# A change to a kernel

A Trainium2 kernel in raw Bass. Each change is traced through the code before it is run; then its result is given, and at the end why.

## The inputs

From the reference program:

~~~python
kernel_name = 'mk_xattn_ffn_d2_seqx_r4_3f2755'
~~~

The reference program's inputs, by name, type and shape:

~~~text
x: float32 [16, 128, 512]
ctx_2048: float32 [16, 128, 512]
L0_xattn_w_in: float32 [384, 128]
L0_xattn_b_in: float32 [384]
L0_xattn_w_out: float32 [128, 128]
L0_xattn_b_out: float32 [128]
L0_xattn_w_ct: float32 [128, 128]
L0_xattn_b_ct: float32 [128]
L0_ffn_weight1: bfloat16 [1408, 512]
L0_ffn_weight2: bfloat16 [1408, 512]
L0_ffn_weight3: bfloat16 [512, 1408]
L1_xattn_wq: float32 [512, 512]
L1_xattn_bq: float32 [512]
L1_xattn_wkv: float32 [1024, 512]
L1_xattn_bkv: float32 [1024]
L1_xattn_wp: float32 [512, 512]
L1_xattn_bp: float32 [512]
L1_ffn_gate_w: float32 [32, 512]
L1_ffn_bias: float32 [32]
L1_ffn_w_gate: float32 [32, 256, 512]
L1_ffn_w_up: float32 [32, 256, 512]
L1_ffn_w_down: float32 [32, 512, 256]
L1_ffn_sg: float32 [256, 512]
L1_ffn_su: float32 [256, 512]
L1_ffn_sd: float32 [512, 256]
~~~

## The kernel

This version passes the check below. Parts that the changes do not touch are left out, as marked.

~~~python
# ... lines 1 to 3 stand in the diff
ALU = mybir.AluOpType
ACT = mybir.ActivationFunctionType
AX = mybir.AxisListType
F32 = mybir.dt.float32
F16 = mybir.dt.float16
BF16 = mybir.dt.bfloat16
U32 = mybir.dt.uint32
P = 128
NB, S, D = 16, 128, 512
EPS = 1e-5
H0, D0 = 8, 16
H1, D1 = 16, 32
BAND = 64
WIN = P + 2 * BAND
QT = D // P
# ... lines 19 to 23 left out
WCOL = 3 * FF * D // P
NBLK = WCOL // BLK
MBLK = FF * D // BLK
SBP = MBLK // BLK // 2
CH = 512
NCH = WCOL // CH
NLV = 15
NE, TOPK = 32, 6
# ... lines 32 to 34 left out
LIMIT = 10.0
RND = 1.5 * 2.0 ** 23
LEVELS = [-1.0, -0.6953125, -0.5234375, -0.39453125, -0.28515625, -0.1845703125, -0.09130859375, 0.0,
# ... lines 38 to 43 stand in the diff
def phase_layer0_attention(nc, T, I):
    ctx = ExitStack()
    sb = lambda n, s, d: ctx.enter_context(nc.sbuf_tensor(n, s, d))
    T["used"] = []
    dma_sem = lambda n: T["ctx"].enter_context(nc.semaphore(n))
    def sem(n):
        T["used"].append(ctx.enter_context(nc.semaphore(n)))
        return T["used"][-1]
    x, wn = T["x"], T["wn"]
    ident, identb = T["ident"], T["identb"]
# ... lines 54 to 56 left out
    bias = sb("bias0", [P, 5], F32)
    bv_row = sb("bv_row", [P, P], F32)
    mask = sb("band_mask", [P, 2, WIN], BF16)
    stats = sb("stats", [P, NB, 6], F32)
    mv = sb("mv", [P, NB, 2], F32)
    std = sb("std", [P, NB, 1], F32)
    rstd = sb("rstd", [P, NB, 1], F32)
    xn = sb("xn", [P, 2, D], F32)
    parts = sb("qk_parts", [P, 2, 3, D], BF16)
    resid = sb("qk_resid", [P, 2, D], F32)
    qst = sb("q_stack", [P, 2, H0, D + 2 * BAND], BF16)
    kst = sb("k_stack", [P, 2, H0, D], BF16)
    va = sb("v_ones", [P, 2, QT, H0, 2 * D0], F32)
    mx = sb("row_max", [P, 2, 4 * QT], F32)
    mparts = sb("max_parts", [16, 2, P], BF16)
    pt = sb("probs_t", [P, 8, 2 * WIN], F32)
    oc = sb("o_cols", [P, D], F32)
    rs = sb("o_recip", [P, 16], F32)
    on = sb("o_rows", [P, QT, H0 * D0], F32)
# ... lines 76 to 79 left out
    sc1 = sb("absmax", [P, NBLK], BF16)
    rsc1 = sb("absmax_recip", [P, NBLK], F32)
    rep = sb("block_scale", [P, NBLK], BF16)
# ... lines 83 to 87 left out
    qf = sb("sc_qf", [SBP, 3, 2], BF16)
    rqf = sb("sc_rqf", [SBP, 3, 2], F32)
    scb = sb("sc_bf", [SBP, 3, 2, BLK], BF16)
# ... lines 91 to 96 stand in the diff
    O = ctx.enter_context(nc.psum_tensor("ps_o", [P, D], F32))
    NF = ctx.enter_context(nc.psum_tensor("ps_nf4", [P, CH], F32))
    G = [ctx.enter_context(nc.psum_tensor(f"ps_g{k}", [P, D], F32)) for k in range(2)]
# ... lines 100 to 109 left out
    s_mr = [dma_sem("a_max_rd0"), dma_sem("a_max_rd1")]
    s_ctx = [dma_sem("a_ctx0"), dma_sem("a_ctx1")]
    s_c, s_cx, s_ko, s_sc = sem("a_const"), sem("a_const_pool"), sem("a_k_ones"), sem("a_sc")
# ... lines 113 to 118 stand in the diff
    s_vp, s_v = sem("a_v_proj"), sem("a_v")
    s_smax, s_mx, s_mT, s_mp = sem("a_smax"), sem("a_max"), sem("a_max_t"), sem("a_max_parts")
    s_s, s_e, s_pv = sem("a_scores"), sem("a_exp"), sem("a_pv")
# ... lines 122 to 124 left out
    def ge(e, s, v):
        if not isinstance(v, int) or v > 0:
            e.wait_ge(s, v)
# ... lines 128 to 133 left out
        for b in range(2):
            body(NB // 2 - 1, NB - 2 + b, b, False, True, b == 1)
    def chunk_cols(qt):
# ... lines 137 to 148 stand in the diff
    mag = [blocked(rises[:, 0:MCOL]), blocked(rises[:, MCOL:2 * MCOL]), blocked(probs[:, 0:MCOL])]
    with nc.Block() as block:
        @block.sync
        def _(sp):
            sp.dma_start(w_in[:], I["w_in_t"].rearrange("e (c o) -> e c o", c=3)).then_inc(s_w, 16)
            sp.dma_start(x[:, 0:4, :], I["x"][0:4].rearrange("b s d -> s b d")).then_inc(s_x[0], 16)
            sp.dma_start(bias[:, 0:3], I["b_in"]).then_inc(s_w, 16)
            sp.dma_start(bias[:, 3:4], I["b_out"]).then_inc(s_w, 16)
            sp.dma_start(bias[:, 4:5], I["b_ct"]).then_inc(s_w, 16)
            sp.dma_start(bv_row[:], row(I["b_in_row"][2 * P:3 * P])).then_inc(s_w, 16)
# ... lines 159 to 167 left out
            def load_stack(i, b, g, n):
                sp.wait_ge(s_pw[b], n)
                for s, (a, c) in enumerate([(0, 0), (0, 1), (1, 0), (1, 1), (0, 2), (2, 0)]):
                    for src, part, dst in ((0, a, qst[16 * s:16 * s + 16, b, 4 * g:4 * g + 4, BAND:BAND + D]),
                                           (1, c, kst[16 * s:16 * s + 16, b, 4 * g:4 * g + 4, :])):
                        sp.dma_start(dst, dr_parts[b][src, 64 * g:64 * g + 64, part, :].rearrange("(h d) t -> d h t", d=D0)).then_inc(s_ld[g], 16)
# ... lines 174 to 199 left out
        def _(pool):
            for m in (ident, identb):
                pool.memset(m[:], 0.0).then_inc(s_cx, 1)
            pool.memset(mask[:], 0.0).then_inc(s_cx, 1)
            pool.wait_ge(s_cx, 3)
            for m in (ident, identb):
                pool.affine_select(out=m[:], in_=m[:], compare_op=ALU.not_equal, fill=1.0, base=0,
                                   pattern=[[-1, P]], channel_multiplier=1).then_inc(s_cx, 1)
            pool.affine_select(out=mask[:], in_=mask[:], compare_op=ALU.is_ge, fill=NEG, base=0,
                               pattern=[[0, 2], [1, WIN]], channel_multiplier=-1).then_inc(s_cx, 1)
            pool.wait_ge(s_cx, 6)
            pool.affine_select(out=mask[:], in_=mask[:], compare_op=ALU.is_ge, fill=NEG, base=2 * BAND,
                               pattern=[[0, 2], [-1, WIN]], channel_multiplier=1).then_inc(s_cx, 1)
# ... lines 213 to 222 left out
            for m, nb in blocks:
                pool.dma_start(dr_sc[m].rearrange("(t p n) -> p t n", p=P, n=nb),
                               sc1[:, m * 88:(m + 1) * 88].rearrange("p (t n) -> p t n", n=nb)).then_inc(s_scw, 16)
# ... lines 226 to 232 left out
            for m, nb in blocks:
                pool.dma_start(rep[:, m * 88:(m + 1) * 88].rearrange("p (t n) -> p t n", n=nb),
                               dr_rep[m].rearrange("(t p n) -> p t n", p=P, n=nb)).then_inc(s_repr, 16)
        @block.scalar
        def _(act):
# ... lines 238 to 241 left out
            act.activation(std[:, 0:FIRST], mv[:, 0:FIRST, 1:2], ACT.Sqrt, bias=T["eps"][:, 0:1]).then_inc(s_std, 1)
            def first_part(i, b, k):
                act.wait_ge(s_proj, 2 * i + 1 + k)
                if k == 0 and (not isinstance(i, int) or i > 0):
                    act.wait_ge(s_pw[1 - b], (8 * (i - b) + 16) if b else 8 * i)
                act.activation(parts[:, k, 0, :], G[k][:], ACT.Identity, bias=bias[:, k:k + 1]).then_inc(s_p1, 1)
# ... lines 248 to 253 stand in the diff
                act.activation(pt[:, c, :], SP[c % 2][:].rearrange("p a w -> p (a w)"), ACT.Exp, scale=D0 ** -0.5).then_inc(s_e, 1)
            def o_copy(u, g):
                act.wait_ge(s_pv, 2 * u + 2)
                ge(act, s_oT, u)
                act.activation(oc[:], O[:], ACT.Copy).then_inc(s_oc, 1)
            def ot_copy(i):
                act.wait_ge(s_ob, i + 1)
                ge(act, s_op, i)
                act.activation(ot[:], G[1][:], ACT.Copy).then_inc(s_otc, 1)
            def relu(i):
                act.wait_ge(s_op, i + 1)
                ge(act, s_y, i)
                act.activation(ro[:], G[0][:], ACT.Relu, bias=bias[:, 3:4]).then_inc(s_ro, 1)
            for i in range(2):
                for k in range(2):
                    first_part(i, i, k)
                if i == 1:
                    act.wait_ge(s_mv, NB)
                    act.activation(std[:, FIRST:NB], mv[:, FIRST:NB, 1:2], ACT.Sqrt, bias=T["eps"][:, 0:1]).then_inc(s_std, 1)
                for k in range(2):
                    second_part(i, k)
                for m in ((0,), (1, 2))[i]:
                    act.wait_ge(s_wn[m], 16)
# ... lines 277 to 285 stand in the diff
                        first_part(i + 2, b, c - 2)
                    if c in (4, 5) and not last:
# ... lines 288 to 293 stand in the diff
                        o_copy(2 * i, 0)
                    if c == 4 and not first:
                        relu(i - 1)
# ... lines 297 to 302 stand in the diff
            pe.wait_ge(s_w, 16 * 7)
            pe.wait_ge(s_cx, 7)
            pe.wait_ge(s_c, 3)
            def proj(i, b, k):
                if k == 0:
                    pe.wait_ge(s_xn, i + 1)
                pe.matmul(G[k][:], w_in[:, k, :], xn[:, b, :], start=True, stop=True).then_inc(s_proj, 1)
            def proj_v(i, b):
                for t in range(QT):
                    mm = pe.matmul(G[0][:, t * P:(t + 1) * P], xn[:, b, t * P:(t + 1) * P], w_in[:, 2, :], start=True, stop=True)
                mm.then_inc(s_vp, 1)
            def smax(u, b, g, c):
                hp, qt = c // QT, c % QT
# ... lines 316 to 326 stand in the diff
                pe.transpose(G[1][0:16, 0:P], mx[:, g, :], ident[:]).then_inc(s_mT, 1)
            def scores(u, b, g, c):
                kp, j = c // 4, c % 4
# ... lines 330 to 332 left out
                pe.matmul(s[:], identb[:], mask[:], start=True, stop=False)
                for k in range(2):
                    kt = 2 * kp + k
                    mm = pe.matmul(s[:, k, :], kst[0:98, b, h, kt * P:(kt + 1) * P],
                                   qst[0:98, b, h, kt * P:kt * P + WIN], start=False, stop=(k == 1))
                mm.then_inc(s_s, 1)
            def pv(u, b, g, kp):
# ... lines 340 to 342 left out
                for k in range(2):
                    kt = 2 * kp + k
                    lo, hi, off = chunk_cols(kt)
                    for j in range(4):
                        mm = pe.matmul(O[32 * j:32 * j + 32, lo:hi], va[:, b, kt, 4 * g + j, :],
                                       pt[:, 4 * kp + j, k * WIN + off:k * WIN + off + hi - lo],
                                       start=(kt == 0), stop=(kt == QT - 1), skip_group_check=True)
                mm.then_inc(s_pv, 1)
            def o_turn(u):
                pe.wait_ge(s_oc, u + 1)
                for t in range(QT):
                    mm = pe.transpose(G[0][:, t * P:(t + 1) * P], oc[:, t * P:(t + 1) * P], ident[:])
                mm.then_inc(s_oT, 1)
            def o_back(i):
                pe.wait_ge(s_on, 2 * i + 2)
                for t in range(QT):
                    mm = pe.transpose(G[1][:, t * P:(t + 1) * P], on[:, t, :], ident[:])
                mm.then_inc(s_ob, 1)
            def out_proj(i):
                pe.wait_ge(s_otc, i + 1)
                pe.wait_ge(s_on, 2 * i + 2)
                pe.matmul(G[0][:], w_out[:], ot[:], start=True, stop=True).then_inc(s_op, 1)
            def ct(i):
                pe.wait_ge(s_y, i + 1)
                pe.matmul(G[1][:], w_ct[:], yy[:], start=True, stop=True).then_inc(s_ct, 1)
            def nf4_sum(m, g, ks):
# ... lines 369 to 376 stand in the diff
            NF_AT = [[], [0, 2], [4, 6], [8], [9, 10], [11], [12, 13], [14]]
            def nf4_mean():
                pe.wait_ge(s_sum, 1)
                pe.matmul(O[:, 0:3], ones[0:SBP, :], sums[0:SBP, :], start=True, stop=True).then_inc(s_sum, 1)
            for i in range(2):
                if i == 1:
                    pe.wait_ge(s_v, 1)
# ... lines 384 to 401 left out
            def body(j, i, b, first, last, final):
                for c in range(8):
# ... lines 404 to 434 left out
                    if c == 6 and not first:
                        if not final:
                            pe.wait_ge(s_v, i + 2)
# ... lines 438 to 440 left out
                for c in range(8):
# ... lines 442 to 466 left out
                    if c == 5:
                        if first:
                            pe.wait_ge(s_v, 2)
# ... lines 470 to 473 left out
                    if c == 7 and not first:
                        if not final:
                            pe.wait_ge(s_mp, 4 * i + 6)
# ... lines 477 to 483 stand in the diff
            i = NB - 1
            pv(2 * i + 1, 1, 1, 1)
            pe.wait_ge(s_on, 2 * i + 1)
            o_turn(2 * i + 1)
            nf4_sum(NCH - 2, 1, NF_KS)
# ... lines 489 to 492 left out
            nf4_sum(NCH - 1, 0, NF_KS)
        @block.vector
        def _(dve):
            dve.memset(T["eps"][:], EPS).then_inc(s_c, 1)
            dve.memset(ones[:], 1.0).then_inc(s_c, 1)
            dve.memset(va[:], 1.0).then_inc(s_c, 1)
            def row_stats(k, lo, hi):
                for b in range(lo, hi):
                    dve.wait_ge(s_x[b // 4], 16)
                    layer_norm_stats(dve, x, b, stats, mv, s_st, s_mv)
# ... lines 503 to 508 stand in the diff
                ge(dve, s_vp, i - 1)
                dve.tensor_scalar(xn[:, b, :], x[:, i, :], mv[:, i, 0:1], rstd[:, i, :],
                                  ALU.subtract, ALU.mult).then_inc(s_xn, 1)
            def resid_part(i, k):
                dve.wait_ge(s_p1, 2 * i + k + 1)
                ge(dve, s_p3, 2 * i + k - 1)
                dve.scalar_tensor_tensor(out=resid[:, k, :], in0=G[k][:], scalar=bias[:, k:k + 1],
                                         in1=parts[:, k, 0, :], op0=ALU.add, op1=ALU.subtract).then_inc(s_res, 1)
# ... lines 517 to 521 left out
                dve.wait_ge(s_ctx[b], 8 * (i - b) + 16)
                ge(dve, s_ct, i)
                dve.tensor_tensor(yy[:], ro[:], ctx_sb[:, b, :], ALU.mult).then_inc(s_y, 1)
# ... lines 525 to 542 stand in the diff
                ge(dve, s_mw, 16 * u)
                dve.tensor_scalar(mparts[:, 0, :], mt, -1.0, None, ALU.mult).then_inc(s_mp, 1)
                dve.wait_ge(s_mp, 2 * u + 1)
                dve.scalar_tensor_tensor(out=mparts[:, 1, :], in0=mt, scalar=-1.0, in1=mparts[:, 0, :],
                                         op0=ALU.mult, op1=ALU.subtract).then_inc(s_mp, 1)
            def o_norm(i, g):
                u = 2 * i + g
                o4 = G[0][:].rearrange("p (a w) -> p a w", w=2 * D0)
                dve.wait_ge(s_oT, u + 1)
                ge(dve, s_on, u)
                dve.reciprocal(rs[:].rearrange("p (a o) -> p a o", o=1), o4[:, :, D0:D0 + 1]).then_inc(s_rs, 1)
# ... lines 554 to 556 left out
                dve.tensor_tensor(on[:, :, 64 * g:64 * g + 64].rearrange("p t (h d) -> p t h d", d=D0),
                                  o4[:, :, 0:D0].rearrange("p (t h) d -> p t h d", t=QT),
                                  rs[:].rearrange("p (t h o) -> p t h o", t=QT, o=1).broadcast_to((P, QT, 4, D0)),
                                  ALU.mult).then_inc(s_on, 1)
            def add_x(i):
                dve.wait_ge(s_ct, i + 1)
                dve.scalar_tensor_tensor(out=x[:, i, :], in0=G[1][:], scalar=bias[:, 4:5], in1=x[:, i, :],
                                         op0=ALU.add, op1=ALU.add).then_inc(s_x1, 1)
            dve.wait_ge(s_w, 16 * 7)
            norm_x(0, 0)
            norm_x(1, 1)
            resid_part(0, 0)
            resid_part(0, 1)
# ... lines 570 to 575 stand in the diff
            resid_part(1, 0)
            resid_part(1, 1)
            third_part(1, 0)
            third_part(1, 1)
            def block_max(m):
# ... lines 581 to 584 left out
                dve.tensor_reduce(sc1[:, m * MBLK // P:(m + 1) * MBLK // P], mag[m][:, :, 0:BLK // 8], AX.X, ALU.max).then_inc(s_sc, 1)
# ... lines 586 to 591 left out
            n = [0]
            def chain(op):
                n[0] += 1
# ... lines 595 to 601 stand in the diff
            dve.tensor_reduce(sums[0:SBP, :], sca[:].rearrange("p m s k -> p m (s k)"), AX.X, ALU.add).then_inc(s_sum, 1)
            dve.wait_ge(s_sum, 2)
            chain(dve.tensor_scalar(mean[:], O[:, 0:3], 1.0 / MBLK, None, ALU.mult))
            chain(dve.tensor_tensor(scb[:], sca[:], mean[0:SBP, :].rearrange("p (m a b) -> p m a b", a=1, b=1)
                                    .broadcast_to((SBP, 3, 2, BLK)), ALU.subtract))
            chain(dve.tensor_reduce(am[:], scb[:], AX.X, ALU.max, apply_absolute_value=True))
            chain(dve.reciprocal(am[:], am[:]))
            chain(dve.tensor_scalar(qf[:], am[:], 128.0, None, ALU.mult))
            chain(dve.reciprocal(rqf[:], qf[:]))
            bc = lambda t: t[:].rearrange("p m (s o) -> p m s o", o=1).broadcast_to((SBP, 3, 2, BLK))
            chain(dve.tensor_tensor(scb[:], scb[:], bc(qf), ALU.mult))
            chain(dve.tensor_scalar(scf[:], scb[:], RND, None, ALU.add))
            chain(dve.tensor_scalar(scf[:], scf[:], -RND, 127.0, ALU.add, ALU.min))
            chain(dve.tensor_scalar(scf[:], scf[:], -128.0, None, ALU.max))
            chain(dve.tensor_tensor(scb[:], scf[:], bc(rqf), ALU.mult))
            dve.tensor_tensor(scb[:], scb[:], mean[0:SBP, :].rearrange("p (m a b) -> p m a b", a=1, b=1)
# ... lines 618 to 643 stand in the diff
                    if c == 1:
                        max_parts(2 * i + 1)
                    if c in (3, 4) and not last:
# ... lines 647 to 677 left out
            nf4_weight(NCH - 3)
            o_norm(NB - 1, 1)
            for c in range(8):
                nf4_compare(NCH - 1, 0, c)
            nf4_weight(NCH - 2)
            gated(NB - 1, 1)
            add_x(NB - 1)
            nf4_weight(NCH - 1)
            dve.tensor_reduce(T["wmax"][:], rep[:, 0:2 * MBLK // P].rearrange("p (m k) -> p m k", m=2), AX.X, ALU.max,
                              apply_absolute_value=True).then_inc(s_nw, 1)
    ctx.close()
def layer_norm_stats(dve, x, b, stats, mv, s_st, s_mv):
    dve.bn_stats(stats[:, b, :], x[:, b, :]).then_inc(s_st, 1)
    dve.wait_ge(s_st, b + 1)
    dve.bn_aggr(mv[:, b, :], stats[:, b, :]).then_inc(s_mv, 1)
def attention_weights(nc, ctx):
    sb = lambda n, s, d: ctx.enter_context(nc.sbuf_tensor(n, s, d))
    sem = lambda n: ctx.enter_context(nc.semaphore(n))
    return {
# ... lines 697 to 699 left out
        "scale": sb("c_wscale", [P, 2, KT], F32),
# ... lines 701 to 717 left out
def round_attention_weights(dve, W, ident, part):
    nat, s_wi = W["nat"], W["s_wi"]
    if part < 2:
        dve.wait_ge(W["s_w"], 32)
        dve.tensor_reduce(W["absmax"][:, part], nat[:, part], AX.X, ALU.max, apply_absolute_value=True).then_inc(s_wi, 1)
    elif part == 2:
        dve.wait_ge(s_wi, 2)
        dve.tensor_scalar(W["scale"][:], W["absmax"][:], 1.0 / 127.0, 1e-8, ALU.mult, ALU.max).then_inc(s_wi, 1)
        dve.wait_ge(s_wi, 3)
        dve.reciprocal(W["recip"][:], W["scale"][:]).then_inc(s_wi, 1)
    elif part < 5:
        m = part - 3
        dve.wait_ge(s_wi, 4)
        for t in range(KT):
            op = dve.tensor_scalar(nat[:, m, t, :], nat[:, m, t, :], W["recip"][:, m, t:t + 1], RND, ALU.mult, ALU.add)
        op.then_inc(s_wi, 1)
    elif part < 7:
        m = part - 5
        dve.wait_ge(s_wi, 5 + m)
        dve.tensor_scalar(W["int"][:, m], nat[:, m], -RND, None, ALU.add).then_inc(W["s_wch"], 1)
    elif part == 7:
        for t in range(KT):
            op = dve.tensor_scalar(W["diag"][:, t, :], ident[:], W["scale"][:, 1, t:t + 1], None, ALU.mult)
        op.then_inc(W["s_wch"], 1)
    else:
        dve.tensor_scalar(W["scale"][:, 0, :], W["scale"][:, 0, :], D1 ** -0.5, None, ALU.mult).then_inc(s_wi, 1)
def phase_layer0_ffn(nc, T, I, W):
    ctx = ExitStack()
    sb = lambda n, s, d: ctx.enter_context(nc.sbuf_tensor(n, s, d))
    sem = lambda n: ctx.enter_context(nc.semaphore(n))
    x, wn, ident, identb, ones = T["x"], T["wn"], T["ident"], T["identb"], T["ones"]
    XS = 2048.0
    GT = 4
    NG = NB // GT
    N = GT * P
# ... lines 753 to 757 left out
    mv = sb("f_mv", [P, GT, 2], F32)
    std = sb("f_std", [P, GT, 1], F32)
    rstd = sb("f_rstd", [P, GT, 1], F32)
    xn = sb("f_xn", [P, 2, D], F32)
    xp = sb("f_parts", [P, GT, 2, D], F16)
    xt = sb("f_xt", [P, 2, KT, NB * P], F16)
    ident16 = sb("f_ident16", [P, P], F16)
# ... lines 765 to 770 left out
    hp = sb("f_hparts", [P, 2, 2, N], F16)
# ... lines 772 to 774 left out
    s_i16, s_st, s_mv, s_std, s_rstd = (sem(n) for n in ("f_id", "f_bn", "f_mv", "f_std", "f_rstd"))
# ... lines 776 to 779 left out
    s_ab, s_si, s_h, s_h1, s_h2 = (sem(n) for n in ("f_ab", "f_silu_done", "f_h_done", "f_h1", "f_h2"))
    s_o, s_x2, s_st3 = sem("f_out"), sem("f_x2"), sem("f_x2_stats")
    def ge(e, s, val):
        if not isinstance(val, int) or val > 0:
            e.wait_ge(s, val)
# ... lines 785 to 817 left out
    def copy_rows(copy, bank, gi, t):
        return copy(xt[:, :, :, bass.ds(gi * N + t * P, P)], bank16(bank, F16).rearrange("p (q k c) -> p q k c", q=2, k=KT))
    with nc.Block() as block:
# ... lines 821 to 824 left out
        def _(pool):
            pool.tensor_copy(ident16[:], ident[:]).then_inc(s_i16, 1)
# ... lines 827 to 830 left out
        def _(pe):
            def turn_rows(bank, gi, t):
                pe.wait_ge(s_lo, GT * gi + t + 1)
                for q in range(2):
                    for kt in range(KT):
                        mm = pe.transpose(bank16(bank, F16)[:, (q * KT + kt) * P:(q * KT + kt + 1) * P],
                                          xp[:, t, q, kt * P:(kt + 1) * P], ident16[:])
                mm.then_inc(s_xT, 1)
            pe.transpose(PS[7][0:2, 0:P], T["wmax"][:], ident[:]).then_inc(s_wmm, 1)
            for p, (what, n, _, _) in enumerate(order):
                if p >= 7:
                    pe.wait_ge(order[p - 7][2], order[p - 7][3])
                if what == "x":
                    if n == 0:
                        pe.wait_ge(s_i16, 1)
                    turn_rows(PS[place(p)], 0, n)
                    continue
                for t, (col, m, f) in enumerate(banks[n]):
                    mm = pe.transpose(bank16(PS[place(p)], BF16)[:, t * P:(t + 1) * P], wn[:, col:col + P], identb[:])
# ... lines 850 to 856 left out
            def hidden(n, g, ft, par):
# ... lines 858 to 861 left out
                for m, bank in ((0, A[par]), (1, B[par])):
# ... lines 863 to 867 left out
                    mm.then_inc(s_ab, 1)
            def down(n, g, ft, par):
                pe.wait_ge(s_h1, n + 1)
                pe.wait_ge(s_h2, n + FREE + 1)
                for t in range(GT):
                    if ft == 0:
                        pe.wait_ge(s_x2, GT * g + t + 1)
                    for q in range(2):
                        mm = pe.matmul(O[t][:], hp[:, par, q, t * P:(t + 1) * P], w3[:, ft, :],
# ... lines 877 to 896 left out
        def _(act):
            copy = lambda d, s: act.activation(d, s, ACT.Copy)
            def root(gi):
                act.wait_ge(s_mv, GT * gi + GT)
                ge(act, s_rstd, 2 * gi)
                act.activation(std[:], mv[:, :, 1:2], ACT.Sqrt, bias=T["eps"][:, 0:1]).then_inc(s_std, 1)
# ... lines 903 to 914 left out
            def tile(n, ft, par):
                act.wait_ge(s_ab, 2 * n + 1)
                act.wait_ge(s_h, n + (FREE if ft == 0 else 1))
                act.activation(sa[:, par, :], A[par][:], ACT.Silu, scale=1.0 / XS).then_inc(s_si, 1)
                act.wait_ge(s_h, n + FREE + 1)
                act.wait_ge(s_o, n + (FREE if ft == 0 else 1))
                act.activation(hp[:, par, 0, :], hf[:, par, :], ACT.Copy).then_inc(s_h1, 1)
# ... lines 922 to 932 left out
        def _(dve):
# ... lines 934 to 938 left out
            def row_stats(gi, t):
# ... lines 940 to 942 left out
                dve.nop(nofuse=True)
                dve.bn_aggr(mv[:, t, :], stats[:, t, :]).then_inc(s_mv, 1)
            def invert(gi):
                dve.wait_ge(s_std, gi + 1)
                dve.reciprocal(rstd[:], std[:]).then_inc(s_rstd, 1)
                dve.wait_ge(s_rstd, 2 * gi + 1)
                dve.tensor_scalar(rstd[:], rstd[:], XS, None, ALU.mult).then_inc(s_rstd, 1)
                dve.wait_ge(s_rstd, 2 * gi + 2)
            def split_rows(gi, t):
# ... lines 952 to 955 left out
                dve.tensor_scalar(xn[:, t % 2, :], rows(gi, t), mv[:, t, 0:1], rstd[:, t, :], ALU.subtract, ALU.mult).then_inc(s_n, 1)
                dve.wait_ge(s_n, i + 1)
                dve.tensor_copy(xp[:, t, 0, :], xn[:, t % 2, :]).then_inc(s_hi, 1)
                dve.wait_ge(s_hi, i + 1)
                dve.tensor_tensor(xp[:, t, 1, :], xn[:, t % 2, :], xp[:, t, 0, :], ALU.subtract).then_inc(s_lo, 1)
# ... lines 961 to 963 left out
            dve.tensor_reduce(wm[:], PS[7][0:2, 0:P], AX.X, ALU.max).then_inc(s_wm, 1)
            dve.wait_ge(s_wm, 1)
            dve.tensor_scalar(wmd[:], ident[0:2, 0:2], wm[:, 0:1], None, ALU.mult).then_inc(s_wm, 1)
# ... lines 967 to 976 left out
            dve.reciprocal(hs[:], hinv[:]).then_inc(s_hs, 1)
# ... lines 978 to 990 left out
            def tile(n, ft, par):
                dve.wait_ge(s_ab, 2 * n + 2)
# ... lines 993 to 997 left out
                dve.tensor_tensor(hp[:, par, 1, :], hf[:, par, :], hp[:, par, 0, :], ALU.subtract).then_inc(s_h2, 1)
            def body(g, last):
                for ft in range(FT):
                    tile(g * FT + ft, ft, ft % 2)
                    if last:
                        if 1 <= ft <= WEIGHT_PARTS:
                            round_attention_weights(dve, W, ident, ft - 1)
# ... lines 1005 to 1016 left out
                for t in range(GT):
                    dve.scalar_tensor_tensor(out=rows(g, t), in0=O[t][:], scalar=hinv[:, 0:1], in1=rows(g, t),
                                             op0=ALU.mult, op1=ALU.add).then_inc(s_x2, 1)
# ... lines 1020 to 1024 left out
def phase_layer1_attention(nc, T, I, W):
    ctx = ExitStack()
    sb = lambda n, s, d: ctx.enter_context(nc.sbuf_tensor(n, s, d))
    sem = lambda n: ctx.enter_context(nc.semaphore(n))
    x, ident, identb, ones = T["x"], T["ident"], T["identb"], T["ones"]
    H, DH, SCALE = H1, D1, D1 ** -0.5
    GB = 2
    GN = GB * P
    NG = NB // GB
    w_int, w_s, diag, wkv, bqk, bv_row, bp_row = (W[k] for k in ("int", "scale", "diag", "kv", "bqk", "bv", "bp"))
# ... lines 1035 to 1038 left out
    mv = sb("c_mv", [P, NB, 2], F32)
    std = sb("c_std", [P, NB, 1], F32)
    rstd = sb("c_rstd", [P, NB, 1], F32)
    ct = sb("c_ctx_t", [P, 2, KT, GN], F32)
    xn = sb("c_xn", [P, D], F32)
# ... lines 1044 to 1050 left out
    qt = sb("c_q_t", [P, 2, KT, GN], F32)
# ... lines 1052 to 1075 left out
    s_q, s_qs, s_qb, s_k, s_kc, s_v, s_vc = (sem(n) for n in
# ... lines 1077 to 1080 left out
    def ge(e, s, val):
        if not isinstance(val, int) or val > 0:
            e.wait_ge(s, val)
# ... lines 1084 to 1098 left out
    with nc.Block() as block:
# ... lines 1100 to 1111 left out
        def _(pool):
            pool.memset(kbd[:], 0.0).then_inc(s_z, 1)
            pool.wait_ge(s_wr, 16 * 5)
            def add_bp(i):
                pool.wait_ge(s_xq, i + 1)
                pool.tensor_tensor(x[:, i, :], x[:, i, :], bp_row[:], ALU.add).then_inc(s_bp, 1)
# ... lines 1118 to 1120 left out
        def _(pe):
# ... lines 1122 to 1138 left out
            def v_proj(g, par, bb, half):
# ... lines 1140 to 1147 left out
                if half == 1:
                    mm.then_inc(s_v, 1)
# ... lines 1150 to 1288 left out
        def _(act):
            act.wait_ge(s_mv, 1)
            act.activation(std[:], mv[:, :, 1:2], ACT.Sqrt, bias=T["eps"][:, 0:1]).then_inc(s_std, 1)
# ... lines 1292 to 1385 left out
        def _(dve):
# ... lines 1387 to 1390 left out
            dve.reciprocal(rstd[:], std[:]).then_inc(s_rstd, 1)
            dve.wait_ge(s_rstd, 1)
            QS = 5
            def row_scale(g, bb):
# ... lines 1395 to 1398 left out
                dve.tensor_scalar(xn[:], x[:, i, :], mv[:, i, 0:1], rstd[:, i, :], ALU.subtract, ALU.mult).then_inc(s_ch, 1)
                dve.wait_ge(s_ch, c0 + 1)
                dve.tensor_reduce(am[:, 0:1], xn[:], AX.X, ALU.max, apply_absolute_value=True).then_inc(s_ch, 1)
# ... lines 1402 to 1404 left out
                dve.reciprocal(rr[:], am[:, 1:2]).then_inc(s_ch, 1)
                dve.tensor_scalar(sxd[:, bb, :], ident[:], am[:, 1:2], None, ALU.mult)
            def row_round(g, bb):
# ... lines 1408 to 1410 left out
                dve.tensor_scalar(xn[:], xn[:], rr[:, 0:1], RND, ALU.mult, ALU.add).then_inc(s_ch, 1)
                dve.wait_ge(s_ch, c0 + 5)
                dve.tensor_scalar(xq[:, bb, :], xn[:], -RND, None, ALU.add).then_inc(s_xq, 1)
            def v_copy(g, par, bb):
                dve.wait_ge(s_v, 2 * g + bb + 1)
                dve.tensor_tensor(v[:, par, bb, :], R[1 - bb][:], bv_row[:], ALU.add).then_inc(s_vc, 1)
# ... lines 1417 to 1440 left out
            def take_max(n, ot):
                dve.wait_ge(s_S, n + 1)
                ge(dve, s_ex, n - 1)
                dve.tensor_reduce(nm[:, ot % 2, :], SB[ot % 2][:], AX.X, ALU.max, negate=True).then_inc(s_nm, 1)
# ... lines 1445 to 1449 left out
            def o_norm(i, bb):
# ... lines 1451 to 1453 left out
                dve.reciprocal(rs[:], sm[:, bb, :]).then_inc(s_rs, 1)
                dve.wait_ge(s_rs, i + 1)
                ge(dve, s_oq, i)
                dve.tensor_tensor(on[:].rearrange("p (h d) -> p h d", d=DH), R[2][:].rearrange("p (h d) -> p h d", d=DH),
                                  rs[:].rearrange("p (h o) -> p h o", o=1).broadcast_to((P, H, DH)), ALU.mult).then_inc(s_om, 1)
                dve.wait_ge(s_om, i + 1)
                dve.tensor_reduce(orr[:], on[:], AX.X, ALU.max, apply_absolute_value=True).then_inc(s_och, 1)
            def o_round(i, bb):
# ... lines 1462 to 1466 left out
                dve.reciprocal(orr[:], oam[:, bb, :]).then_inc(s_och, 1)
                dve.wait_ge(s_och, c0 + 3)
                dve.tensor_scalar(on[:], on[:], orr[:, 0:1], RND, ALU.mult, ALU.add).then_inc(s_och, 1)
                dve.wait_ge(s_och, c0 + 4)
                ge(dve, s_oqT, i)
                dve.tensor_scalar(oq[:], on[:], -RND, None, ALU.add).then_inc(s_oq, 1)
# ... lines 1473 to 1477 left out
            def add_x(i):
                dve.wait_ge(s_os, i + 1)
                dve.wait_ge(s_bp, i + 1)
                dve.tensor_tensor(x[:, i, :], x[:, i, :], od[:], ALU.add).then_inc(s_x3, 1)
# ... lines 1482 to 1525 left out
def phase_layer1_moe(nc, T, I, out):
    ctx = ExitStack()
    sb = lambda n, s, d: ctx.enter_context(nc.sbuf_tensor(n, s, d))
    sem = lambda n: ctx.enter_context(nc.semaphore(n))
    x, ident, ones = T["x"], T["ident"], T["ones"]
# ... lines 1531 to 1533 left out
    GT = 4 * P
# ... lines 1535 to 1549 left out
    def ge(e, s, val):
        if not isinstance(val, int) or val > 0:
            e.wait_ge(s, val)
# ... lines 1553 to 1558 left out
    bias = sb("d_bias", [P, NE], F32)
    lg = sb("d_logits", [P, NB, NE], F32)
    first = ExitStack()
    sbf = lambda n, s, d: first.enter_context(nc.sbuf_tensor(n, s, d))
    gwt = sbf("d_gate_t", [P, KT, NE], F32)
    mv = sbf("d_mv", [P, NB, 2], F32)
    std = sbf("d_std", [P, NB, 1], F32)
    rstd = sbf("d_rstd", [P, NB, 1], F32)
# ... lines 1567 to 1573 left out
    with nc.Block() as block:
        @block.sync
        def _(sp):
            sp.dma_start(gwt[:], I["gate_t"].rearrange("(k p) e -> p k e", p=P)).then_inc(s_w, 16)
            sp.dma_start(bias[:], row(I["gate_bias"])).then_inc(s_w, 16)
# ... lines 1579 to 1607 left out
        def _(act):
            act.wait_ge(s_mv, 1)
            act.activation(std[:], mv[:, :, 1:2], ACT.Sqrt, bias=T["eps"][:, 0:1]).then_inc(s_std, 1)
# ... lines 1611 to 1616 left out
        def _(dve):
# ... lines 1618 to 1621 left out
            dve.reciprocal(rstd[:], std[:]).then_inc(s_rstd, 1)
            dve.wait_ge(s_rstd, 1)
            for b in range(NB):
                dve.tensor_scalar(h[:, b, :], x[:, b, :], mv[:, b, 0:1], rstd[:, b, :], ALU.subtract, ALU.mult).then_inc(s_h, 1)
# ... lines 1626 to 1640 left out
    mask = sb("d_mask", [P, NB, NE], F32)
# ... lines 1642 to 1670 left out
    s_oh, s_lm, s_lc, s_ltn, s_lst = (sem(n) for n in ("d_onehot_done", "d_list_mm", "d_list_copy", "d_list_turn", "d_list_done"))
# ... lines 1672 to 1688 left out
    with nc.Block() as block:
        @block.gpsimd
        def _(pool):
# ... lines 1692 to 1721 left out
            def scatter(e, par, start):
# ... lines 1723 to 1729 left out
                for a in range(2):
                    pool.indirect_dma_start(out, bass.IndirectOffsetOnAxis(ap=sst[:, par, a:a + 1], axis=0),
                                            yo[:, par, a, :], None, compute_op=ALU.add).then_inc(s_sc, 16)
# ... lines 1733 to 1766 left out
        def _(pe):
            def lists_half(q, half):
# ... lines 1769 to 1776 left out
                mm.then_inc(s_lm, 1)
# ... lines 1778 to 1887 left out
        def _(act):
            act.wait_ge(s_ch, 1)
            act.activation(tmp[1][:], tmp[0][:], ACT.Exp, scale=-1.0).then_inc(s_act, 1)
# ... lines 1891 to 1899 left out
            def list_copy(q):
                act.wait_ge(s_lm, 2 * q + 2)
# ... lines 1902 to 1915 left out
            def weigh(e, par):
                for a in range(2):
# ... lines 1918 to 1920 left out
                    act.activation(yo[:, par, a, :], YP[a], ACT.Copy,
                                   scale=gw[:, bass.ds(e, 1), a:a + 1].rearrange("p o a -> p (o a)")).then_inc(s_yo, 1)
# ... lines 1923 to 1940 left out
        def _(dve):
            n = [0]
            def chain(op):
                n[0] += 1
                op.then_inc(s_ch, 1)
                dve.wait_ge(s_ch, n[0])
# ... lines 1947 to 1954 left out
            def add(j):
                for c in range(4):
                    b = 4 * j + c
                    dve.wait_ge(s_y, b + 1)
                    dve.tensor_tensor(x[:, b, :], x[:, b, :], YB[c % 2][:], ALU.add).then_inc(s_add, 1)
            def onehots(q, half, tiles):
                if tiles[0] == 0 and not (isinstance(q, int) and q == 0):
                    dve.wait_ge(s_lm, 2 * q + half - 1)
# ... lines 1963 to 1968 left out
            def list_done(q):
                m = [LSTEPS * q]
                def step(op):
# ... lines 1972 to 1986 left out
                dve.tensor_tensor(of(gw), lw[:], lists[:, :, :, 4], ALU.add).then_inc(s_lst, 1)
# ... lines 1988 to 2072 left out
def build(nc, I, out, stop=9):
    with ExitStack() as ctx:
        sb = lambda n, s, d: ctx.enter_context(nc.sbuf_tensor(n, s, d))
        T = {
            "ctx": ctx,
            "x": sb("x_sb", [P, NB, D], F32),
            "ident": sb("ident", [P, P], F32),
            "identb": sb("identb", [P, P], BF16),
# ... lines 2081 to 2085 left out
        with nc.sbuf_tensor("nf4_w", [P, WCOL], BF16) as wn, ExitStack() as ahead:
            T["wn"] = wn
            phase_layer0_attention(nc, T, I)
            W = attention_weights(nc, ahead)
# ... lines 2090 to 2140 left out
    I = {k[3:]: nc.dram_tensor(k, v.shape, mybir.dt.from_np(v.dtype), kind="ExternalInput").ap() for k, v in arrays.items()}
# ... lines 2142 to 2145 left out
~~~

## The check

Each version is built for the chip and then run in the instruction-level simulator with its race detector on. The run must end, and the outputs must be finite and agree with the reference within bounds. A version can fail by a data race, a semaphore race, a deadlock, NaN or inf, wrong values, a read of memory that it has not written, or a refusal by the build. The simulator fills memory that was never written with NaN and refuses most reads of bytes that still belong to an earlier tile.

## Change 1, to the kernel above

~~~diff
--- before.py
+++ after.py
@@ -1,3 +1,4 @@
+import math
 from contextlib import ExitStack
 import concourse.bass as bass
 from concourse import mybir
@@ -38,6 +39,11 @@
           0.07958984375, 0.1611328125, 0.24609375, 0.337890625, 0.44140625, 0.5625, 0.72265625, 1.0]
 STEPS = [-0.84765625, -0.609375, -0.458984375, -0.33984375, -0.2353515625, -0.138671875, -0.045654296875,
          0.039794921875, 0.1201171875, 0.203125, 0.291015625, 0.388671875, 0.5, 0.640625, 0.859375]
+NDV = 10
+TINY = 1.2e-38
+def between(step):
+    return step + 2.0 ** (math.frexp(step)[1] - 9)
+SIGN_BASE = LEVELS[0] + sum((LEVELS[k + 1] - LEVELS[k]) / 2 for k in range(NDV, NLV))
 def row(ap):
     n = ap.shape[0]
     return ap.rearrange("(o n) -> o n", o=1).broadcast_to((P, n))
@@ -91,6 +97,10 @@
     lvl = sb("nf4_scaled", [P, 2, CH], BF16)
     above = sb("nf4_above", [P, 2, NLV, CH], F16)
     ident16 = sb("ident_f16", [P, P], F16)
+    half16 = sb("nf4_half_step", [P, NLV - NDV, P], F16)
+    cut = sb("nf4_sign_at", [P, NLV - NDV], F32)
+    nmr = sb("neg_mean_rstd", [P, NB, 1], F32)
+    masked = sb("masked_scores", [P, 2, 2, WIN], BF16)
     ones = T["ones"]
     M = [ctx.enter_context(nc.psum_tensor(f"ps_max{k}", [P, 2, WIN], F32)) for k in range(2)]
     SP = [ctx.enter_context(nc.psum_tensor(f"ps_sc{k}", [P, 2, WIN], F32)) for k in range(2)]
@@ -113,6 +123,7 @@
     s_st, s_mv, s_std, s_rstd = sem("a_bn"), sem("a_mv"), sem("a_std"), sem("a_rstd")
     s_sum, s_nf = sem("a_sc_sum"), sem("a_nf4")
     s_abs, s_fold = sem("a_nf4_magnitudes"), sem("a_nf4_fold")
+    s_sg, s_cut, s_nmr = sem("a_nf4_sign"), sem("a_nf4_sign_at"), sem("a_neg_mean_rstd")
     s_i16, s_lv, s_ab, s_lm, s_nw = sem("a_ident_f16"), sem("a_nf4_scaled"), sem("a_nf4_above"), sem("a_nf4_mm"), sem("a_nf4_done")
     s_xn, s_proj, s_p1, s_res, s_p2, s_p3 = (sem(n) for n in
         ("a_xn", "a_proj", "a_part1", "a_resid", "a_part2", "a_part3"))
@@ -137,12 +148,14 @@
         lo, hi = max(0, qt * P - BAND), min(D, qt * P + P + BAND)
         return lo, hi, lo - (qt * P - BAND)
     blocks = [(0, 8), (1, 8), (2, 22)]
-    NF_INC = 9
+    NF_INC = 6
+    NSG = NLV - NDV
     nb = CH // BLK
     blocked = lambda t: t.rearrange("p (n k) -> p n k", k=BLK)
     columns = lambda m: blocked(wn[:, bass.ds(m * CH, CH)])
     of_block = lambda t, m: t[:, bass.ds(m * nb, nb)].rearrange("p (n o) -> p n o", o=1).broadcast_to((P, nb, BLK))
     FIRST = 4
+    SIGN_AT = [[[10], [11], [], [], [], [], [12], [13, 14]], [[10], [], [11], [], [], [12], [13], [14]]]
     rises = above[:].rearrange("p g l c -> p (g l c)").bitcast(BF16)
     probs = pt[:].rearrange("p c w -> p (c w)").bitcast(BF16)
     MCOL = MBLK * BLK // P
@@ -248,6 +261,15 @@
             def second_part(i, k):
                 act.wait_ge(s_res, 2 * i + k + 1)
                 act.activation(parts[:, k, 1, :], resid[:, k, :], ACT.Copy).then_inc(s_p2, 1)
+            def norm_x(i, b):
+                ge(act, s_proj, 2 * i - 2)
+                ge(act, s_vp, i - 1)
+                act.activation(xn[:, b, :], x[:, i, :], ACT.Identity, bias=nmr[:, i, :], scale=rstd[:, i, :]).then_inc(s_xn, 1)
+            def nf4_sign(m, g, k):
+                if k == NDV:
+                    act.wait_ge(s_lv, m + 1)
+                    ge(act, s_lm, m - 1)
+                act.activation(above[:, g, k, :], lvl[:, g, :], ACT.Sign, bias=cut[:, k - NDV:k - NDV + 1]).then_inc(s_sg, 1)
             def exps(u, c):
                 act.wait_ge(s_s, 8 * u + c + 1)
                 ge(act, s_pv, 2 * u - 1 + (c // 4))
@@ -277,9 +299,15 @@
                     act.activation(mag[m], blocked(wn[:, m * MCOL:(m + 1) * MCOL]), ACT.Abs).then_inc(s_abs, 1)
             act.activation(kst[96:98].rearrange("p b h t -> p (b h t)"), ones[96:98, 0:1].broadcast_to((2, 2 * H0 * D)),
                            ACT.Copy).then_inc(s_ko, 1)
+            act.wait_ge(s_cut, NSG)
+            act.wait_ge(s_nmr, 2)
             def body(j, i, b, first, last, final):
+                if not last:
+                    norm_x(i + 2, b)
                 for c in range(8):
                     exps(2 * i, c)
+                    for k in SIGN_AT[0][c]:
+                        nf4_sign(2 * i, 0, k)
                     if c == 2 and not first:
                         o_copy(2 * i - 1, 1)
                     if c in (2, 3) and not last:
@@ -288,6 +316,8 @@
                         second_part(i + 2, c - 4)
                 for c in range(8):
                     exps(2 * i + 1, c)
+                    for k in SIGN_AT[1][c]:
+                        nf4_sign(2 * i + 1, 1, k)
                     if c == 1 and not first:
                         ot_copy(i - 1)
                     if c == 3:
@@ -297,6 +327,8 @@
             batches(act, body)
             o_copy(2 * NB - 1, 1)
             ot_copy(NB - 1)
+            for k in range(NDV, NLV):
+                nf4_sign(NCH - 1, 0, k)
             relu(NB - 1)
         @block.tensor
         def _(pe):
@@ -316,11 +348,10 @@
                 lo, hi, off = chunk_cols(qt)
                 m = M[c % 2]
                 ge(pe, s_mx, 8 * u + c - 1)
-                pe.matmul(m[:, :, off:off + hi - lo], identb[:], mask[:, :, off:off + hi - lo], start=True, stop=False)
                 for k in range(2):
                     h = 4 * g + 2 * hp + k
                     mm = pe.matmul(m[:, k, off:off + hi - lo], qst[0:96, b, h, BAND + qt * P:BAND + qt * P + P],
-                                   kst[0:96, b, h, lo:hi], start=False, stop=(k == 1))
+                                   kst[0:96, b, h, lo:hi], start=True, stop=True)
                 mm.then_inc(s_smax, 1)
             def max_t(u, g):
                 pe.wait_ge(s_mx, 8 * u + 8)
@@ -369,8 +400,10 @@
                 pe.wait_ge(s_ab, NF_INC * m + NF_INC)
                 if ks[0] == 0:
                     ge(pe, s_nw, m)
+                if NDV in ks:
+                    pe.wait_ge(s_sg, NSG * m + NSG)
                 for k in ks:
-                    mm = pe.matmul(NF[:], ident16[:], above[:, g, k, :], start=(k == 0), stop=(k == NLV - 1), skip_group_check=True)
+                    mm = pe.matmul(NF[:], ident16[:] if k < NDV else half16[:, k - NDV, :], above[:, g, k, :], start=(k == 0), stop=(k == NLV - 1), skip_group_check=True)
                 if ks[-1] == NLV - 1:
                     mm.then_inc(s_lm, 1)
             NF_KS = [0, 2, 4, 6] + list(range(8, NLV))
@@ -477,7 +510,7 @@
                         else:
                             pe.wait_ge(s_otc, i)
                         ct(i - 1)
-            pe.wait_ge(s_i16, 1)
+            pe.wait_ge(s_i16, 1 + NSG)
             pe.wait_ge(s_ko, 1)
             pe.wait_ge(s_cx, 9)
             batches(pe, body)
@@ -503,6 +536,8 @@
                 dve.wait_ge(s_std, k + 2)
                 dve.reciprocal(rstd[:, lo:hi], std[:, lo:hi]).then_inc(s_rstd, 1)
                 dve.wait_ge(s_rstd, k + 1)
+                dve.scalar_tensor_tensor(out=nmr[:, lo:hi], in0=mv[:, lo:hi, 0:1], scalar=-1.0, in1=rstd[:, lo:hi],
+                                         op0=ALU.mult, op1=ALU.mult).then_inc(s_nmr, 1)
             row_stats(0, 0, FIRST)
             def norm_x(i, b):
                 ge(dve, s_proj, 2 * i - 2)
@@ -525,18 +560,22 @@
             def v_copy(i, b):
                 dve.wait_ge(s_vp, i + 1)
                 ge(dve, s_pv, 4 * i - 4)
-                for t in range(QT):
-                    op = dve.tensor_tensor(va[:, b, t, :, 0:D0], G[0][:, t * P:(t + 1) * P].rearrange("p (h d) -> p h d", d=D0),
-                                           bv_row[:].rearrange("p (h d) -> p h d", d=D0), ALU.add)
-                op.then_inc(s_v, 1)
+                dve.tensor_tensor(va[:, b, :, :, 0:D0], G[0][:].rearrange("p (t h d) -> p t h d", t=QT, d=D0),
+                                  bv_row[:].rearrange("p (o h d) -> p o h d", o=1, d=D0).broadcast_to((P, QT, H0, D0)),
+                                  ALU.add).then_inc(s_v, 1)
             def take_max(u, g, c):
                 hp, qt = c // QT, c % QT
                 lo, hi, off = chunk_cols(qt)
                 dve.wait_ge(s_smax, 8 * u + c + 1)
                 if c == 0:
                     ge(dve, s_mT, u - 1)
-                dve.tensor_reduce(mx[:, g, 8 * hp + qt:8 * hp + qt + QT + 1:QT], M[c % 2][:, :, off:off + hi - lo],
-                                  AX.X, ALU.max).then_inc(s_mx, 1)
+                ge(dve, s_mx, 8 * u + c - 1)
+                dve.nop(nofuse=True)
+                for k in range(2):
+                    at = 8 * hp + QT * k + qt
+                    op = dve.tensor_tensor_reduce(masked[:, c % 2, k, off:off + hi - lo], M[c % 2][:, k, off:off + hi - lo], mask[:, k, off:off + hi - lo],
+                                                  1.0, -3e38, ALU.add, ALU.max, mx[:, g, at:at + 1])
+                op.then_inc(s_mx, 1)
             def max_parts(u):
                 mt = G[1][0:16, 0:P]
                 dve.wait_ge(s_mT, u + 1)
@@ -570,6 +609,9 @@
             v_copy(0, 0)
             dve.wait_ge(s_cx, 7)
             dve.tensor_copy(ident16[:], ident[:]).then_inc(s_i16, 1)
+            for k in range(NDV, NLV):
+                dve.tensor_scalar(half16[:, k - NDV, :], ident[:], (LEVELS[k + 1] - LEVELS[k]) / 2, None, ALU.mult).then_inc(s_i16, 1)
+                dve.memset(cut[:, k - NDV:k - NDV + 1], -between(STEPS[k])).then_inc(s_cut, 1)
             third_part(0, 0)
             third_part(0, 1)
             row_stats(1, FIRST, NB)
@@ -595,7 +637,8 @@
                 op.then_inc(s_nf, 1)
                 dve.wait_ge(s_nf, n[0])
             dve.wait_ge(s_sc, 3)
-            chain(dve.reciprocal(rsc1[:], sc1[:]))
+            chain(dve.tensor_scalar(rsc1[:], sc1[:], TINY, None, ALU.max))
+            chain(dve.reciprocal(rsc1[:], rsc1[:]))
             for c in range(8):
                 take_max(1, 1, c)
             dve.wait_ge(s_scr, 16)
@@ -618,26 +661,27 @@
                               .broadcast_to((SBP, 3, 2, BLK)), ALU.add).then_inc(s_sc, 1)
             def nf4_scale(m, g):
                 ge(dve, s_ab, NF_INC * (m - 1))
-                dve.tensor_tensor(blocked(lvl[:, g, :]), columns(m), of_block(rsc1, m), ALU.mult).then_inc(s_lv, 1)
+                ge(dve, s_sg, NSG * (m - 1))
+                dve.scalar_tensor_tensor(out=blocked(lvl[:, g, :]), in0=columns(m), scalar=-TINY, in1=of_block(rsc1, m),
+                                         op0=ALU.add, op1=ALU.mult).then_inc(s_lv, 1)
             def nf4_compare(m, g, c):
                 if c == 0:
                     dve.wait_ge(s_lv, m + 1)
                     ge(dve, s_lm, m - 1)
-                for k in range(2 * c, min(2 * c + 2, NLV)):
-                    op = dve.tensor_scalar(above[:, g, k, :], lvl[:, g, :], STEPS[k], LEVELS[k + 1] - LEVELS[k], ALU.is_gt, ALU.mult)
-                op.then_inc(s_ab, 1)
-                if c == 4:
+                if c < 5:
+                    for k in range(2 * c, 2 * c + 2):
+                        op = dve.tensor_scalar(above[:, g, k, :], lvl[:, g, :], STEPS[k], LEVELS[k + 1] - LEVELS[k], ALU.is_gt, ALU.mult)
+                    op.then_inc(s_ab, 1)
+                if c == 5:
                     dve.wait_ge(s_ab, NF_INC * m + 4)
                     dve.tensor_tensor(above[:, g, 0:8:2, :], above[:, g, 0:8:2, :], above[:, g, 1:8:2, :], ALU.add).then_inc(s_ab, 1)
             def nf4_weight(m):
                 dve.wait_ge(s_lm, m + 1)
                 dve.wait_ge(s_repr, 48)
-                dve.scalar_tensor_tensor(out=columns(m), in0=blocked(NF[:]), scalar=LEVELS[0], in1=of_block(rep, m),
+                dve.scalar_tensor_tensor(out=columns(m), in0=blocked(NF[:]), scalar=SIGN_BASE, in1=of_block(rep, m),
                                          op0=ALU.add, op1=ALU.mult).then_inc(s_nw, 1)
             nf4_scale(0, 0)
             def body(j, i, b, first, last, final):
-                if not last:
-                    norm_x(i + 2, b)
                 for c in range(8):
                     if not final:
                         take_max(2 * i + 2, 0, c)
~~~

### Trace

1. Hunks in order.
- Top: `NDV = 10`, `TINY`, `between`, `SIGN_BASE`.
- Buffers: `half16` [P,5,P] F16, `cut` [P,5], `nmr` [P,NB,1], `masked` [P,2,2,WIN] BF16. Semaphores `s_sg`, `s_cut`, `s_nmr`.
- Constants: `NF_INC` 9 to 6, `NSG` = 5, table `SIGN_AT`.
- ScalarE: new `norm_x` (writes `xn`, increments `s_xn`) and `nf4_sign` (writes `above[:, g, 10..14]`), two waits before the body, a tail of signs.
- TensorE: `smax` loses its mask matmul, each k is start and stop; `nf4_sum` waits on `s_sg` and uses `half16`; `s_i16` wait becomes 6.
- VectorE: `nmr` computed, `v_copy` as one op, `take_max` by `tensor_tensor_reduce`, tables built, `rsc1` clamped, `nf4_scale` with -TINY and a `s_sg` wait, compares only for k<10, `nf4_weight` base changed, `norm_x` removed from the body.

2. Sign arithmetic. Is Sign ever zero? For step 0.5, `frexp` gives exponent 0, so `between` adds 2^-9. The bf16 spacing at 0.5 is 2^-8, so the cut lies halfway between two bf16 values. The bf16 `lvl` cannot hit it. Sign is +1 exactly when lvl > step. With diagonal d/2, each k gives ±d/2, and `SIGN_BASE` adds the missing Σd/2 for k = 10..14: either 0 or d relative to `LEVELS[0]`. Example d: 0.337890625 - 0.24609375 = 47/512, whose half is exact in F16. The values agree with the old sum.

3. Zero blocks. Formerly 0·inf gave NaN, which the comparison took as false. Sign of NaN would spread. Now `sc1` = 0 is clamped to 1.2e-38, reciprocal about 8.3e37, and (0 - TINY)·8.3e37 = -1, so no step is passed: level -1 as before. For ordinary w, TINY vanishes; a zero in a normal block gives a tiny negative, and no step is at zero. The two ops on `rsc1` each go through `chain`, which waits, so the in-place read is ordered.

4. `s_ab` counts. `nf4_compare` at c=0..4 increments once each, k = 0..9, and c=5 once: 6 = `NF_INC`. At c=5 it waits for 6m+4, which covers c=0..3, that is rows 0..7 which the fold reads. `nf4_sum` waits 6m+6. For m=0: 6; m=16: 102; m=32: 198. `NF_KS` uses 0,2,4,6,8.. so rows 8 and 9 stand alone. Consistent.

5. `s_sg` counts. `SIGN_AT[0]` lists 10,11,12,13,14 and `SIGN_AT[1]` the same five, in order. Each m gets 5. TensorE waits 5m+5 only in the list containing 10; rows 11..14 follow in later lists on the same queue, already covered. `above[g]` reuse: ScalarE waits `s_lm` ≥ m-1 at k=10, that is the sum of m-2 finished; m=2 needs 1. `lvl[g]` reuse: `nf4_scale(m)` waits `s_ab` 6(m-1) and `s_sg` 5(m-1), all readers of m-2. m=32: 186 and 155. Closed by `ge(dve, s_sg, NSG * (m - 1))`.

6. Does a first sign write over magnitudes? `rises` aliases `above`, and `mag[0]` and `mag[1]` fill columns 0..11263. Sign rows of g=0 start at column 5120. The sign waits `s_lv` ≥ 1, incremented by `nf4_scale(0, 0)`, which follows the `s_sc` waits and the reductions. Ordered.

7. Could the signs deadlock? After the body TensorE sums NCH-2 = 31 and VectorE weights NCH-3 = 30, so unit u appears to sum m = u-1; the exact calls are left out. Signs of m = u-1 come in ScalarE's unit u-1, interleaved with the `exps` of that unit, before anything of unit u. They need `s_lv` = u, from VectorE's preceding unit. At the end, signs of m=32 need `s_lm` 31 (sum 30) and `s_lv` 33, and `ot_copy(NB - 1)` precedes them, so the output projection is not held. No cycle appears in printed lines.

8. `norm_x` on ScalarE. Formula x·rstd + (-mean·rstd): `nmr` is built after `dve.wait_ge(s_rstd, k + 1)`. ScalarE waits `s_nmr` ≥ 2, covering both halves of `nmr`, `rstd` and, through the statistics, `x`. Its own std op for rows 4..15 is issued earlier in the i==1 prelude, so the wait can be met. For batch 2: `s_proj` ≥ 2 and `s_vp` ≥ 1, slot 0 free. Batch 3: 4 and 2. Batch 15 (body 13): 28 and 14, batches up to 13 read. Bodies 14 and 15 are `last` and skip it.

9. `s_xn` now has two incrementing engines. VectorE makes 1 and 2; ScalarE makes the third only after `s_nmr` ≥ 2, issued on VectorE's FIFO queue after `norm_x(1, 1)`. First_part(1) had also waited on `s_proj`, which needs `s_xn` 2. So no wait can be met by the wrong increment. `add_x(i)` rewrites `x[:, i, :]` only after `s_ct`, which descends from that `xn`. Could the head-of-body wait block ScalarE? It needs proj_v(i), which TensorE's `s_v` waits (i+2 in body i) place by body i-1. It does not depend on body i's exps.

10. `smax` in PSUM. M[k] is [P,2,256] fp32, 2048 bytes, one bank. The second `start=True` clears written bits, not data, as the Trainium skill's PSUM page states. Neither half accumulates, so half 0 survives, the same shape as `proj_v`'s four writes. Every column VectorE reads, off to off+hi-lo, is written. Bank reuse waits `s_mx` ≥ 8u+c-1.

11. `take_max`. One PSUM input (M) and one SBUF input (`mask`), legal; the output is BF16 in SBUF. `mask` is complete at `s_cx` 7, awaited by VectorE before `ident16`, well before any printed `take_max`. Slots: `masked[c%2]` last written at c-2, awaited at 8u+c-1; u=0,c=0 gives -1, skipped; u=1,c=0 gives 7, met. Columns: at = 8hp+4k+qt, up to 15, identical to the old stepped slice. The increment sits on k=1; VectorE is strict FIFO, so k=0 is done too. Init -3e38 is below any masked score. `max_t` still waits 8u+8. The sum (in0+in1)·1.0 then max is what the argument order suggests; the signature is not printed.

12. `v_copy`: in0 [P,4,8,16] contiguous, in1 broadcast over t, output strides 256,32,1. Three free dims, as in `o_norm`'s multiply. `s_v` still counts one per batch.

13. Tables. `s_i16`: 1+5 = 6 matches `1 + NSG`; `s_cut` reaches 5 before ScalarE's body. New bytes per partition: 1280+20+64+2048 = 3412; the printed large buffers come to roughly 190 KiB against about 208, so space is not tight.

14. Weighing: no count fails and no access is unordered in the printed lines. The riskiest new access is ScalarE writing `xn[:, b, :]` while TensorE may read it, closed by `ge(act, s_proj, 2 * i - 2)` and `ge(act, s_vp, i - 1)`. What remains is the unseen placement of `nf4_scale` and `proj_v`, and the accumulator form's details. The forecast is a pass.

Verdict before the run: it passes the check (chance of passing: 78 in 100).

### Result

The version passed the check. It also gave the right result on a Trainium2 chip.

## Why change 1 passed

A near version failed with a data race:

~~~text
RaceCondition: Single-core race (core 0)
WRITE(masked_scores) without proper synchronization with prior op WRITE(masked_scores) which is DVE instruction #66, but this WRITE is only synchronized with DVE instructions through #64.
Prior Instruction I-2946 : DVE TENSOR_TENSOR_REDUCE_ADD_MAX out=[dt.bfloat16@masked_scores_set+64:[[256, 128], [1, 192]], dt.float32@row_max_set:[[32, 128], [1, 1]]] in=[dt.float32@ps_max0_set+64:[[512, 128], [1, 192]], dt.bfloat16@band_mask_set+64:[[512, 128], [1, 192]], -300000000000000000000000000000000000000, 1] isa_opcode=174 verify=True op_name=TENSOR_TENSOR_REDUCE_ADD_MAX rd1_en=True subdim=0 shape=CustomDveShape.TTSS imm2=0.0 row=1 perf_max=0 stateful=False 
[cut]
~~~

From that version to this one:

~~~diff
--- before.py
+++ after.py
@@ -101,5 +101,5 @@
     cut = sb("nf4_sign_at", [P, NLV - NDV], F32)
     nmr = sb("neg_mean_rstd", [P, NB, 1], F32)
-    mx_junk = sb("masked_scores", [P, WIN], BF16)
+    masked = sb("masked_scores", [P, 2, 2, WIN], BF16)
     ones = T["ones"]
     M = [ctx.enter_context(nc.psum_tensor(f"ps_max{k}", [P, 2, WIN], F32)) for k in range(2)]
@@ -570,8 +570,9 @@
                 if c == 0:
                     ge(dve, s_mT, u - 1)
+                ge(dve, s_mx, 8 * u + c - 1)
                 dve.nop(nofuse=True)
                 for k in range(2):
                     at = 8 * hp + QT * k + qt
-                    op = dve.tensor_tensor_reduce(mx_junk[:, off:off + hi - lo], M[c % 2][:, k, off:off + hi - lo], mask[:, k, off:off + hi - lo],
+                    op = dve.tensor_tensor_reduce(masked[:, c % 2, k, off:off + hi - lo], M[c % 2][:, k, off:off + hi - lo], mask[:, k, off:off + hi - lo],
                                                   1.0, -3e38, ALU.add, ALU.max, mx[:, g, at:at + 1])
                 op.then_inc(s_mx, 1)
~~~

The easiest place to break was the discarded output of `tensor_tensor_reduce` in `take_max`. Each call issues two such ops, k=0 and k=1, with no wait between them, and only the second carries `op.then_inc(s_mx, 1)`. In the near version both wrote `mx_junk[:, off:off + hi - lo]`, the same bytes. The message names the prior writer: `ps_max0_set+64`, 192 columns, first column of `row_max`, which is g=0, c=0, k=0. The second writer is cut off; it is likely k=1 of the same call, since the new write is synchronized only through #64 and the prior one is #66.

The rule comes from the message: two overlapping writes on VectorE still need a wait or an explicit drain between them.

This version gives each op its own bytes, `masked[:, c % 2, k, ...]`, so k=0 and k=1 are disjoint, as are calls c and c-1. A slot comes back at c-2, and `ge(dve, s_mx, 8 * u + c - 1)` covers it. At u=0, c=2 it waits for 1, the increment of c=0. At u=1, c=0 it waits for 7, that is u=0, c=6. The FIFO queue puts the unmarked k=0 before the k=1 that increments. Having only the slots or only the wait was not run.

The trace in hindsight. The forecast was right. Step 11 decided it: it found `masked[c%2]` last written at c-2 and awaited at 8u+c-1, with k=0 covered by k=1's increment. It did not say that the k index is what separates the two unwaited writes of one call, which the near run's message points to, if its cut-off second writer is k=1. Step 7 rested on left-out calls, and step 11 guessed the argument order of `tensor_tensor_reduce`. Step 13's total of roughly 190 KiB is an estimate from partly unseen buffers. The pass settles all three for this program, and the chip's right result supports the argument order too.

To carry over. When a fused reduction brings a discarded elementwise output, treat that output as a real write: check that ops with no wait or explicit drain between them get disjoint bytes, and that each slot's reuse comes after an explicit drain or a wait that covers its last writer, such as one on an increment carried by that writer or by a later compute instruction of the same engine.
